# Two point-cloud graph-attention layers, grouped-query attention and a feed-forward stage

A Trainium2 kernel in raw Bass, and a series of changes to it. Each change is traced through the code, then its result is given.

The kernel ranks the points of each cloud by a key, gathers features in sorted order through one-hot matmuls, and runs two graph-attention layers over windows of sorted points. Each layer walks 8 pairs of batches in a hardware loop of two pairs, unrolled into ticks, so that scores, `Exp`, the sum in `ps_z`, the product `AN` and the output matmul of different steps overlap on the tensor, scalar, vector and pool engines. Value tables go through `VP` to DRAM and back on the sync engine. Two-slot SBUF tiles and PSUM banks pass between engines under hand-written semaphores, whose thresholds count steps (`base0 + g`), pairs (`n`) or DMA increments of 16. Grouped-query attention and a feed-forward stage follow on the same engines.

## The inputs

The reference program's inputs, by name, type and shape:

~~~text
x: float32 [16, 32, 512]
ctx_4096: float32 [16, 512, 512]
L0_xattn_W_lin1: float32 [64, 256]
L0_xattn_b_lin1: float32 [64]
L0_xattn_W_lin2: float32 [64, 256]
L0_xattn_b_lin2: float32 [64]
L0_xattn_W_conv1: float32 [32, 64]
L0_xattn_W_conv2: float32 [64, 64]
L0_xattn_W_conv3: float32 [32, 128]
L0_attn_Wq: float32 [512, 4096]
L0_attn_bq: float32 [4096]
L0_attn_Wk: float32 [512, 1024]
L0_attn_bk: float32 [1024]
L0_attn_Wv: float32 [512, 1024]
L0_attn_bv: float32 [1024]
L0_attn_Wo: float32 [4096, 512]
L0_attn_bo: float32 [512]
L0_ffn_Wq: float32 [64, 512]
L0_ffn_Wr: float32 [48, 64]
L0_ffn_aux_keys: float32 [128, 64]
L0_ffn_aux_values: float32 [128, 512]
L0_ffn_Wvd: float32 [32, 512]
L0_ffn_Wvu: float32 [512, 32]
L0_ffn_Wu1: float32 [128, 512]
L0_ffn_bu1: float32 [128]
L0_ffn_Wu2: float32 [1, 128]
L0_ffn_bu2: float32 [1]
L0_ffn_gate_w1: float32 []
L0_ffn_gate_bias: float32 []
L0_ffn_log_rel: float32 [128]
~~~

## The kernel

This version passes the check below. Parts that the changes do not touch are left out, as marked.

~~~python
import math
from contextlib import ExitStack
import numpy as np
import concourse.bass as bass
from concourse import mybir
F32 = mybir.dt.float32
F16 = mybir.dt.float16
BF16 = mybir.dt.bfloat16
I32 = mybir.dt.int32
ALU = mybir.AluOpType
ACT = mybir.ActivationFunctionType
AX = mybir.AxisListType.X
B, C, N = 16, 32, 512
M = 4
K = 10
BITS = 10
HD = 32
EPS = 1e-5
PERMS = ([2, 0, 3, 1], [1, 3, 0, 2])
OUTC = (32, 64)
PAIRS = B // 2
WIN = 16
TOK = 6
BLKS = 8
STEPT = BLKS * TOK
STEPS = -(-N // STEPT)
NCOL = STEPT * K
LASTT = N - (STEPS - 1) * STEPT
PADL = 5
POSW = 544
HG = 4
CH = N // 128
TW = STEPS * STEPT
CHUNKS = -(-STEPS // 2)
VCH = [128, 128, 128, 128, POSW - 512]
VUNITS = ([[(0, 0), (0, 1), (0, 2), (0, 3)], [(1, 0), (1, 1), (1, 2), (1, 3)], [(0, 4), (1, 4)]],
          [[(0, 0), (0, 1)], [(0, 2), (0, 3)], [(1, 0), (1, 1)], [(1, 2), (1, 3)], [(0, 4), (1, 4)]])
NHEAD, NGRP, DH = 32, 8, 128
REP = NHEAD // NGRP
HID = 512
TOKENS = B * C
TILES = TOKENS // 128
KC = HID // 128
BOT, RDIM, NSLOT, VB = 64, 48, 128, 32
# ... lines 45 to 73 left out
def build(nc, io, out):
    ctx = ExitStack()
    def sb(name, shape, dt, c=ctx):
        return c.enter_context(nc.sbuf_tensor(name, shape, dt))
    def sem(name):
        return ctx.enter_context(nc.semaphore(name))
    def view(tensor, rows, offset, dims):
        a = tensor[rows, ...] if not isinstance(rows, slice) else tensor[rows]
        return bass.AP(tensor=a.tensor, offset=a.offset + offset, ap=[list(a.ap[0])] + [list(d) for d in dims])
    ps = [ctx.enter_context(nc.psum_tensor(f"bank{i}", [128, 512], F32)) for i in range(7)]
    ps_t = ctx.enter_context(nc.psum_tensor("bank_t", [128, 1024], F16))
# ... lines 85 to 100 left out
    FF = sb("FF", [64, 2 * PAIRS + 1, N], F32)
# ... lines 102 to 116 left out
    TT = sb("TT", [128, CH, 2, 2, C], F16, g1)
    R = sb("R", [128, 2, 2, 2, 2, POSW], F16, g1)
    LB = sb("LB", [128, 2, 2, 2, POSW, HG], F16, g1)
# ... lines 120 to 127 left out
    WD = [sb(f"WD{i}", [128, OUTC[i]], F32, g1) for i in range(2)]
    W4 = [sb(f"W4{i}", [128, OUTC[i]], F32, g1) for i in range(2)]
    WB = [sb(f"WB{i}", [128, HG, OUTC[i]], F32, g1) for i in range(2)]
# ... lines 131 to 142 left out
    XQ = sb("XQ", [128, 3, 64], I32, early)
    HX = sb("HX", [128, 3, 2, 64], I32, early)
    hm = sb("hm", [128, 4, 2, 64], I32, early)
    SP1 = sb("SP1", [128, 3, 3, 64], I32, early)
    KEY = sb("KEY", [128, M, 64], I32, early)
    KEYT = sb("KEYT", [128, M, 64], I32, early)
    K64 = sb("K64", [64, N], F32, early)
    XS = sb("XS", [128, 3, 3, 64], I32, early)
    early.close()
    late = ExitStack()
    VP = sb("VP", [128, 2, N], F32, late)
    S = sb("S", [128, 2, NCOL], F32, late)
    A = sb("A", [128, 2, NCOL], F32, late)
    AN = sb("AN", [128, 2, NCOL], F32, late)
    rZ = sb("rZ", [128, 2, NCOL], F32, late)
    fy = sb("fy", [128, N], F32, late)
    F2 = sb("F2", [128, N], F32, late)
    h3 = sb("h3", [64, N], F32, late)
    xt = sb("xt", [64, N], F32, late)
    XC = sb("XC", [128, N], F32, late)
    late.close()
    g1.close()
    g2 = ExitStack()
    XN = sb("XN", [128, TILES, HID], F32, g2)
    LN = sb("LN", [128, TILES, HID], F32, g2)
    XT = sb("XT", [128, KC, TOKENS], F32, g2)
# ... lines 169 to 185 left out
    PT = sb("PT", [128, TILES, 4, 128], F32, g2)
    CT = sb("CT", [128, TILES, REP, 4, C], F32, g2)
# ... lines 188 to 206 left out
    AV = sb("AV", [NSLOT, HID], F32, g2)
# ... lines 208 to 250 left out
    mts_ready = sem("mts_ready")
    mb_ready = sem("mb_ready")
    d_ready = sem("d_ready")
    e_ready = sem("e_ready")
    z_ready = sem("z_ready")
    rz_ready = sem("rz_ready")
    an_ready = sem("an_ready")
    o_ready = sem("o_ready")
    o_used = sem("o_used")
    h3_mm = sem("h3_mm")
    graph_done = sem("graph_done")
    xn_in = sem("xn_in")
    aw_in = sem("aw_in")
# ... lines 264 to 289 left out
    ffn_vec = sem("ffn_vec")
    out_written = sem("out_written")
    w_split = sem("w_split")
    mte_ready = sem("mte_ready")
    vp_mm = sem("vp_mm")
    vp_ready = sem("vp_ready")
    v_out = [sem(f"v_out{i}") for i in range(2)]
    v_in = [sem(f"v_in{i}") for i in range(3)]
    xt_in = sem("xt_in")
    onehot_ready = sem("onehot_ready")
    pad_ready = sem("pad_ready")
    half_ready = sem("half_ready")
    lba_ready = sem("lba_ready")
# ... lines 303 to 311 left out
    COMPARES = M * (3 * CH - 1)
# ... lines 313 to 318 left out
    row_ready = sem("row_ready")
    SOFT = 4
    FEAT = (3, 7)
    q_dram = nc.dram_tensor("q_scratch", [3, B * N], I32, kind="Internal").ap()
    v_dram = [nc.dram_tensor(f"values_scratch{L}", [2, 2, POSW, HG * OUTC[L]], F32, kind="Internal").ap()
              for L in range(2)]
    k_dram = nc.dram_tensor("key_scratch", [M, B * N], I32, kind="Internal").ap()
    class Order:
        def __init__(self, eng, s):
            self.eng, self.s, self.n = eng, s, 0
        def did(self, ins):
            ins.then_inc(self.s, 1)
            self.n += 1
            return ins
        def sync(self):
            self.eng.wait_ge(self.s, self.n)
        def step(self, ins):
            self.did(ins)
            self.sync()
    TICKS = 2 * STEPS + 4
    def steps_of(L, i):
        n = i * 2 + L * PAIRS
        return [(u, n + u, n * STEPS + u * STEPS) for u in range(2)]
    def place(T, k):
        g = T - k
        return (g // STEPS, g % STEPS, g) if 0 <= g < 2 * STEPS else None
    def v_stored(L, n, j, s):
        def stores(units):
            return sum(len({b for b, _ in unit}) for k, unit in enumerate(units) if k % 2 == s) * 16
        one = stores(VUNITS[L])
        return (n * one if L == 0 else (n - PAIRS) * one + PAIRS * stores(VUNITS[0])) + stores(VUNITS[L][:j])
    block = ctx.enter_context(nc.Block())
    from_pairs = lambda a: a.rearrange("(q b) c n -> (b c) q n", b=2)
    @block.sync
    def _(sp):
        for d in range(3):
            sp.dma_start(coord[B * d:B * d + B, :], io["ctx_4096"][:, d, :]).then_inc(coord_in, 16)
        for name, tile in small.items():
            sp.dma_start(tile[:, :], io[name]).then_inc(consts_in, 16)
        sp.dma_start(FF[:, PAIRS:2 * PAIRS, :], from_pairs(io["x"])).then_inc(x_in, 16)
        for i in range(2):
            sp.dma_start(Wl[i][:, :], io[f"wlin{i}"]).then_inc(w_in, 16)
            sp.dma_start(Wc[i][:, :], io[f"wconv{i}T"]).then_inc(w_in, 16)
            sp.dma_start(bl[i][:, :], io[f"blin{i}"].rearrange("(k a) -> k a", a=1)).then_inc(w_in, 16)
        sp.wait_ge(zeros_done, 1)
        for b in range(2):
            r, c = slice(32 * b, 32 * b + 32), slice(32 * b, 32 * b + 32)
            sp.dma_start(W3ab[r, c], io["wconv3T"][0:32, :]).then_inc(w_in, 16)
            sp.dma_start(W3ab[64 + 32 * b:96 + 32 * b, c], io["wconv3T"][32:64, :]).then_inc(w_in, 16)
            sp.dma_start(W3c[64 * b:64 * b + 64, c], io["wconv3T"][64:128, :]).then_inc(w_in, 16)
        sp.wait_ge(q_ready, 1)
        for d in range(3):
            sp.dma_start(q_dram[d, :].rearrange("(b n) -> b n", n=N), qi[B * d:B * d + B, :]).then_inc(q_out, 16)
        sp.wait_ge(q_out, 48)
        sp.dma_start(XQ[:, :, :], q_dram.rearrange("d (p n) -> p d n", n=64)).then_inc(q_back, 16)
        sp.wait_ge(key_ready, 1)
        sp.dma_start(k_dram.rearrange("m (p n) -> p m n", n=64), KEY[:, :, :]).then_inc(key_out, 16)
        sp.wait_ge(key_out, 16)
        for m in range(M):
            sp.dma_start(K64[B * m:B * m + B, :], k_dram[m, :].rearrange("(b n) -> b n", n=N).bitcast(F32))\
              .then_inc(key_back, 16)
        with sp.Fori(0, B // 2) as h:
            for u in range(2):
                sp.wait_ge(kb_used, 1 + h * 2)
                sp.dma_start(kb_ring[:, u, :, :],
                             k_dram[:, bass.ds(h * 2 * N + u * N, N)].bitcast(F32).partition_broadcast(128))\
                  .then_inc(kb_in[u], 16)
        def centres(n, u):
            sp.wait_ge(fs_ready, n + 1)
            for b in range(2):
                for half in range(2):
                    r0 = 64 * half + 32 * b
                    for m in range(M):
                        sp.dma_start(R[32 * m:32 * m + 32, u, b, half, 1, 0:N], C2H[r0:r0 + 32, u, 0:N])\
                          .then_inc(ctr_in, 16)
        centres(0, 0)
        for L in range(2):
            oc = OUTC[L]
            wide = HG * oc
            nunit = len(VUNITS[L])
            if L == 1:
                sp.wait_ge(slots_zero, 2)
            with sp.Fori(0, PAIRS // 2) as i:
                for u, n, base in steps_of(L, i):
                    out0 = n * nunit if L == 0 else (n - PAIRS) * nunit + PAIRS * len(VUNITS[0])
                    for j, unit in enumerate(VUNITS[L]):
                        sp.wait_ge(vp_ready, out0 + (j + 1))
                        for b in sorted({b for b, _ in unit}):
                            cs_ = [c for bb, c in unit if bb == b]
                            p = VCH[cs_[0]]
                            col = [k for k, (bb, _) in enumerate(unit) if bb == b][0] * wide
                            dst = v_dram[L][u, b, 128 * cs_[0]:128 * cs_[0] + p * len(cs_), :]
                            sp.dma_start(dst.rearrange("(c p) n -> p c n", p=p),
                                         VP[0:p, j % 2, col:col + wide * len(cs_)].rearrange("p (c n) -> p c n", n=wide))\
                              .then_inc(v_out[j % 2], 16)
                    for s in range(2):
                        sp.wait_ge(v_out[s], v_stored(L, n, nunit, s))
                    sp.nop(nofuse=True)
                    for c in range(CHUNKS):
                        if c == 3:
                            centres(n + 1, 1 - u)
                        nst = min(2, STEPS - 2 * c)
                        if c >= 3:
                            sp.wait_ge(o_ready, base + (2 * c - 4))
                        elif u == 1:
                            sp.wait_ge(o_ready, base + (2 * c - 3) if c < 2 else base)
                        for b in range(2):
                            vd = v_dram[L]
# ... lines 427 to 432 left out
                    if L == 1:
                        sp.wait_ge(pair_done, 1 + n)
                        sp.nop(nofuse=True)
                        q = i * 2 + u
                        sp.dma_start(xt[:, :], from_pairs(io["x"])[:, bass.ds(q, 1), :]).then_inc(xt_in, 16)
                        sp.dma_start(XC[0:64, :], FF[:, bass.ds(q, 1), :]).then_inc(xt_in, 16)
                        sp.dma_start(XC[64:128, :], FF[:, bass.ds(q + PAIRS, 1), :]).then_inc(xt_in, 16)
        sp.wait_ge(graph_done, 1)
        for u in range(2):
            sp.dma_start(XN[64 * u:64 * u + 64, :, :], FF[:, PAIRS:2 * PAIRS, :].rearrange("p (t u) n -> p u t n", u=2)[:, u, :, :])\
              .then_inc(xn_in, 16)
        for tile, name in ((cosT, "cos"), (sinT, "sin"), (causal, "causal")):
            sp.dma_start(tile[:, :], io[name]).then_inc(aw_in, 16)
        sp.dma_start(bq[:, :], io["bqT"]).then_inc(aw_in, 16)
        sp.dma_start(bk[:, :], io["bkT"]).then_inc(aw_in, 16)
        sp.dma_start(bv[:, :], io["bv"].rearrange("(a n) -> a n", a=1)).then_inc(aw_in, 16)
        sp.dma_start(bo[:, :], io["bo"].rearrange("(a n) -> a n", a=1)).then_inc(aw_in, 16)
        wq_v = io["Wq"].rearrange("(k p) n -> p k n", p=128)
        wk_v = io["Wk"].rearrange("(k p) n -> p k n", p=128)
        wv_v = io["Wv"].rearrange("(k p) n -> p k n", p=128)
        wo_v = io["Wo"].rearrange("(h p) n -> p h n", p=128)
        with sp.Fori(0, NGRP // 2) as h:
            for u in range(2):
                sp.wait_ge(v_mm, 1 + h * 2)
                sp.dma_start(wqkv[:, u, :, 0:REP * DH],
                             wq_v[:, :, bass.ds(h * (2 * REP * DH) + u * REP * DH, REP * DH)]).then_inc(wqkv_in[u], 16)
                sp.dma_start(wqkv[:, u, :, REP * DH:(REP + 1) * DH],
                             wk_v[:, :, bass.ds(h * (2 * DH) + u * DH, DH)]).then_inc(wqkv_in[u], 16)
                sp.dma_start(wqkv[:, u, :, (REP + 1) * DH:],
                             wv_v[:, :, bass.ds(h * (2 * DH) + u * DH, DH)]).then_inc(wqkv_in[u], 16)
                sp.wait_ge(wo_used, 1 + h * 2)
                sp.dma_start(wo[:, u, :, :], wo_v[:, bass.ds(h * (2 * REP) + u * REP, REP), :]).then_inc(wo_in[u], 16)
        kp = lambda a: a.rearrange("(k p) n -> p k n", p=128)
        for tile, src in ((fWq, kp(io["fWqT"])), (avT, kp(io["avT"])), (wvd, kp(io["WvdT"])), (wu1, kp(io["Wu1T"])),
# ... lines 467 to 470 left out
        for i, name in enumerate(("bu2", "gate_w1", "gate_bias")):
            sp.dma_start(sc3[:, i:i + 1], io[name].partition_broadcast(128)).then_inc(fw_in, 16)
        tokens = lambda a: a.rearrange("(t b) c n -> (b c) t n", b=4)
        for t in range(TILES):
# ... lines 475 to 478 left out
    def _(pool):
# ... lines 480 to 491 left out
        o.sync()
        pool.wait_ge(consts_in, 16 * len(small))
        o.did(pool.tensor_copy(ident_bf[:, :], ident[:, :]))
        o.did(pool.tensor_copy(ident_h[:, :], ident[:, :]))
        o.sync()
        pool.memset(cnt[:, :, :], 0.0).then_inc(zeros_done, 1)
        def sorted_by_head(n, u, b):
            pool.wait_ge(pad_ready, n * 2 + (b + 1))
            pool.nop(nofuse=True)
            for h in range(2):
                ins = pool.tensor_scalar(LB[:, u, b, :, :, h], R[:, u, b, :, 0, :], headmask[:, h:h + 1], 1.0,
                                         ALU.mult, ALU.mult)
            ins.then_inc(half_ready, 1)
# ... lines 505 to 507 left out
        for L in range(2):
            if L == 1:
                pool.wait_ge(pair_done, 1 + PAIRS)
                pool.memset(Vr[:, :, :], 0.0).then_inc(slots_zero, 1)
            with pool.Fori(0, PAIRS // 2) as i:
                pairs = steps_of(L, i)
                base0 = pairs[0][2]
                for T in range(TICKS):
                    if place(T, 2):
                        u, t, g = place(T, 2)
                        pool.wait_ge(rz_ready, base0 + (g + 1))
                        if g >= 2:
                            pool.wait_ge(o_ready, base0 + (g - 1))
                        pool.tensor_tensor(AN[:, g % 2, :], A[:, g % 2, :], rZ[:, g % 2, :], ALU.mult)\
                            .then_inc(an_ready, 1)
                    if place(T, 0):
                        u, t, g = place(T, 0)
# ... lines 525 to 539 left out
    def _(act):
        for L in range(2):
            oc = OUTC[L]
            act.wait_ge(weff_mm, 3 * L + 1)
            act.activation(WD[L][:, :], ps_ga[:, 0:oc], ACT.Copy).then_inc(weff_ev, 1)
            act.wait_ge(weff_mm, 3 * L + 2)
            act.wait_ge(zeros_done, 1)
            for r in range(4):
                q = (r % 2) * oc
                act.activation(Wcc[L][32 * r:32 * r + 32, q:q + oc], ps_p[32 * r:32 * r + 32, 0:oc], ACT.Copy)\
                   .then_inc(act_order, 1)
            act.wait_ge(weff_mm, 3 * L + 3)
            act.activation(be[L][0:2 * oc, :], ps_mb[0:2 * oc, 0:1], ACT.Copy).then_inc(weff_ev, 1)
        act.wait_ge(key_turned, 1)
        act.activation(kcol[:, :, :], ps_mt[:, 0:CH * 64].rearrange("p (c k) -> p c k", c=CH), ACT.Copy)\
           .then_inc(kcol_ready, 1)
        act.wait_ge(ln_var, 1)
        act.activation(rs[0:64, :, 0], mv[0:64, :, 1], ACT.Sqrt, bias=eps_col[0:64, :]).then_inc(ln_std, 1)
        def turned_points(n):
            act.wait_ge(turned, n + 1)
            for half in range(2):
                ins = act.activation(TT[:, :, :, half, :],
                                     ps_t[:, 0:CH * 128].rearrange("p (k h b c) -> p k h b c", h=2, b=2, c=C)[:, :, half],
                                     ACT.Copy)
            ins.then_inc(tt_ready, 1)
        def sorted_points(n, u, k):
            b, mp = k // 2, k % 2
            act.wait_ge(perm_mm, n * 4 + (k + 1))
            for m in range(2):
                for half in range(2):
                    r0 = 64 * m + 32 * half
                    d0 = 32 * (2 * mp + m)
                    ins = act.activation(R[d0:d0 + 32, u, b, half, 0, PADL:PADL + N], ps_p[r0:r0 + 32, :], ACT.Copy)
            ins.then_inc(perm_ev, 1)
        def sorted_by_head(n, u, b):
            act.wait_ge(pad_ready, n * 2 + (b + 1))
            for h in (2, 3):
                ins = act.activation(LB[:, u, b, :, :, h], R[:, u, b, :, 0, :], ACT.Copy, scale=headmask[:, h:h + 1])
            ins.then_inc(lba_ready, 1)
        def value_units(L, n, u):
            nunit = len(VUNITS[L])
            out0 = n * nunit if L == 0 else (n - PAIRS) * nunit + PAIRS * len(VUNITS[0])
            for j, unit in enumerate(VUNITS[L]):
                act.wait_ge(vp_mm, out0 + (j + 1))
                if j >= 2:
                    act.wait_ge(v_out[j % 2], v_stored(L, n, j - 1, j % 2))
                elif u == 1:
                    act.wait_ge(v_out[j % 2], v_stored(L, n, 0, j % 2))
                p = VCH[unit[0][1]]
                w = len(unit) * HG * OUTC[L]
                act.activation(VP[0:p, j % 2, 0:w], (ps_p[:, :], ps_t32)[j % 2][0:p, 0:w], ACT.Copy)\
                   .then_inc(vp_ready, 1)
        turned_points(0)
        for k in range(4):
            sorted_points(0, 0, k)
        for b in range(2):
            sorted_by_head(0, 0, b)
        for L in range(2):
            with act.Fori(0, PAIRS // 2) as i:
                pairs = steps_of(L, i)
                base0 = pairs[0][2]
                act.wait_ge(pair_done, 1 + pairs[0][1])
                def std(u, n):
                    act.wait_ge(var_ready, n + 1)
                    act.activation(mt_[u][0:2 * OUTC[L], 3:4], mt_[u][0:2 * OUTC[L], 1:2], ACT.Sqrt,
                                   bias=eps_col[0:2 * OUTC[L], :]).then_inc(std_ready, 1)
                def std3(u, n):
                    act.wait_ge(var3_ready, n - (PAIRS - 1))
                    act.activation(mh[u][:, 2:3], mh[u][:, 1:2], ACT.Sqrt, bias=eps_col[0:64, :])\
                       .then_inc(std3_ready, 1)
                for T in range(TICKS):
                    if place(T, 0) and place(T, 0)[1] == 0:
                        u = place(T, 0)[0]
                        value_units(L, pairs[u][1], u)
                    if T == STEPS + 4:
                        std(0, pairs[0][1])
                    if L == 1 and T == STEPS + 6:
                        std3(0, pairs[0][1])
                    if place(T, 1):
                        u, t, g = place(T, 1)
                        act.wait_ge(d_ready, base0 + (g + 1))
                        if g >= 2:
                            act.wait_ge(an_ready, base0 + (g - 1))
                        act.activation(A[:, g % 2, :], S[:, g % 2, :], ACT.Exp, scale=1.0 / math.sqrt(HD))\
                           .then_inc(e_ready, 1)
                    if place(T, 0):
                        u, t, g = place(T, 0)
                        act.wait_ge(mts_ready, base0 + (g + 1))
                        if g >= 1:
                            act.wait_ge(mb_ready, base0 + g)
                        act.activation(view(MTe, slice(0, 120), 0, [[HG * WIN, 8], [HG, WIN], [1, HG]]),
                                       view(MTs, slice(0, 120), 0, [[HG, 8], [0, WIN], [1, HG]]), ACT.Copy)\
# ... lines 632 to 644 left out
        for k in range(KC):
            act.wait_ge(xt_mm, k + 1)
            act.activation(XT[:, k, :], ps[k][:, :], ACT.Copy).then_inc(xt_ready, 1)
        with act.Fori(0, NGRP) as g:
            act.wait_ge(v_mm, 1 + g + 1)
# ... lines 650 to 652 left out
            act.wait_ge(sm_ready, g + 1)
            act.activation(pr[:, :, :], pr[:, :, :], ACT.Exp).then_inc(ex_ready, 1)
            act.wait_ge(pt_mm, g + 1)
            for b in range(4):
# ... lines 657 to 659 left out
            for t in range(TILES):
# ... lines 661 to 663 left out
                act.activation(CT[:, t, :, :, :].rearrange("p r b s -> p b r s"), ps[4 + t % 2][:, :].rearrange("p (b r s) -> p b r s", b=4, r=REP),
                               ACT.Copy).then_inc(ct_ready, 1)
        act.wait_ge(ln2_var, 2)
        act.activation(rs2[:, :, 0], mv2[:, :, 1], ACT.Sqrt, bias=eps_col[:, :]).then_inc(ln2_std, 1)
        for k in range(KC):
            act.wait_ge(xt_mm, KC + k + 1)
            act.activation(XT[:, k, :], ps[k][:, :], ACT.Copy).then_inc(xt_ready, 1)
        act.wait_ge(ffn_mm, 1)
        act.activation(quT[:, :], ps[4][0:BOT, :], ACT.Copy).then_inc(ffn_act, 1)
        act.wait_ge(ffn_mm, 2)
        act.activation(rkT[:, :], ps[5][0:RDIM, 0:NSLOT], ACT.Copy).then_inc(ffn_act, 1)
        act.wait_ge(ffn_mm, 3)
        act.activation(t1T[:, :], ps[6][0:VB, 0:NSLOT], ACT.Copy).then_inc(ffn_act, 1)
        act.wait_ge(ffn_mm, 4)
        act.activation(gl[:, 0, :], ps[0][:, :], ACT.Identity, bias=bu1[:, :]).then_inc(ffn_act, 1)
        act.wait_ge(ffn_mm, 5)
        act.activation(rqT[:, :], ps[1][0:RDIM, :], ACT.Copy).then_inc(ffn_act, 1)
        act.wait_ge(ffn_mm, 6)
        act.activation(AV[:, :], ps[2][:, :], ACT.Copy).then_inc(ffn_act, 1)
        act.wait_ge(ffn_vec, 1)
        act.activation(gl[:, 2, :], gl[:, 1, :], ACT.Tanh, scale=math.sqrt(2 / math.pi)).then_inc(ffn_act, 1)
        act.wait_ge(ffn_vec, 2)
        act.activation(gt[:, 0, :], mv2[:, :, 1], ACT.Ln, bias=1.0).then_inc(ffn_act, 1)
        act.wait_ge(ffn_vec, 4)
        act.activation(at[:, :, :], at[:, :, :], ACT.Exp).then_inc(ffn_act, 1)
        act.wait_ge(ffn_vec, 5)
        act.activation(gt[:, 4, :], gt[:, 3, :], ACT.Sigmoid).then_inc(ffn_act, 1)
# ... lines 691 to 699 left out
        def turn():
            for k in range(KC):
                for t in range(TILES):
                    ins = pe.transpose(ps[k][:, 128 * t:128 * t + 128], LN[:, t, 128 * k:128 * k + 128], ident[:, :])
                ins.then_inc(xt_mm, 1)
# ... lines 705 to 797 left out
    def _(pe):
        pe.wait_ge(w_in, 16 * 12)
        pe.wait_ge(consts_in, 16 * len(small))
        for L in range(2):
            oc = OUTC[L]
            if L:
                pe.wait_ge(weff_ev, 2)
            for part, off in ((0, 128), (1, 0)):
                for m in range(M):
                    mi = PERMS[L].index(m)
                    ins = pe.matmul(ps_ga[32 * m:32 * m + 32, part * 64:part * 64 + oc],
                                    Wl[L][:, off + mi:off + mi + 125:4], Wc[L][:, :], start=True, stop=True)
            ins.then_inc(weff_mm, 1)
            pe.wait_ge(w4_ready, L + 1)
            pe.matmul(ps_p[:, 0:oc], fold[:, :], W4[L][:, :], start=True, stop=True).then_inc(weff_mm, 1)
            for b in range(2):
                ins = pe.matmul(ps_mb[oc * b:oc * b + oc, 0:1], Wc[L][:, :], bl[L][:, :], start=True, stop=True)
            ins.then_inc(weff_mm, 1)
        pe.wait_ge(key_back, 64)
        for c in range(CH):
            ins = pe.transpose(ps_mt[:, 64 * c:64 * c + 64], K64[:, 128 * c:128 * c + 128], ident[0:64, 0:64])
        ins.then_inc(key_turned, 1)
        def turn_points(n, u):
            pe.wait_ge(fs_ready, n + 1)
            pe.nop(nofuse=True)
            for c in range(CH):
                ins = pe.transpose(ps_t[:, 128 * c:128 * c + 128], C2H[:, u, 128 * c:128 * c + 128], ident_h[:, :])
            ins.then_inc(turned, 1)
        def sort_points(n, k):
            b = k // 2
            pe.wait_ge(onehot_ready, n * 4 + (k + 1))
            if k == 0:
                pe.wait_ge(tt_ready, n + 1)
            else:
                pe.wait_ge(perm_ev, n * 4 + k)
            for m in range(2):
                for c in range(CH):
                    ins = pe.matmul(ps_p[64 * m:64 * m + 64, :], TT[:, c, b, :, :], P1H[:, k % 2, m, c, :],
                                    start=(c == 0), stop=(c == CH - 1))
            ins.then_inc(perm_mm, 1)
# ... lines 838 to 852 left out
        def scores(base0, u, t, g):
            if g >= 2:
                pe.wait_ge(s_ready, base0 + (g - 1))
            for k in range(BLKS):
                at0 = (t * BLKS + k) * TOK
                for b in range(2):
                    dst = ps_ga[64 * b:64 * b + 64, (g % 2) * 256 + 32 * k:(g % 2) * 256 + 32 * k + 32]
                    for j, (l, r) in enumerate(((0, 0), (0, 1), (1, 0))):
                        ins = pe.matmul(dst, LB[:, u, b, l, at0:at0 + WIN, :], R[:, u, b, r, :, at0:at0 + WIN],
                                        start=(j == 0), stop=(j == 2))
            ins.then_inc(ga_ready, 1)
# ... lines 864 to 869 left out
        for L in range(2):
            oc = OUTC[L]
            with pe.Fori(0, PAIRS // 2) as i:
                pairs = steps_of(L, i)
                base0 = pairs[0][2]
                pe.wait_ge(pair_done, 1 + pairs[0][1])
                def last_conv(u, n):
                    pe.wait_ge(f2_ready, n - (PAIRS - 1))
                    pe.nop(nofuse=True)
                    pe.wait_ge(xt_in, (n - PAIRS) * 48 + 48)
                    pe.nop(nofuse=True)
                    pe.matmul(ps_t32[0:64, :], W3ab[:, :], XC[:, :], start=True, stop=False)
                    pe.matmul(ps_t32[0:64, :], W3c[:, :], F2[:, :], start=False, stop=True).then_inc(h3_mm, 1)
                for T in range(TICKS):
# ... lines 884 to 899 left out
                                            ident_bf[0:120, 0:120], start=True, stop=True)
                        ins.then_inc(mb_ready, 1)
                    if place(T, 2):
                        u, t, g = place(T, 2)
                        pe.wait_ge(e_ready, base0 + (g + 1))
                        if g >= 1:
                            pe.wait_ge(rz_ready, base0 + g)
                        pe.matmul(ps_z[:, 0:NCOL], group[:, :], A[:, g % 2, :], start=True, stop=True)\
                          .then_inc(z_ready, 1)
                    if place(T, 0):
                        u, t, g = place(T, 0)
                        pe.wait_ge(s_ready, base0 + (g + 1))
                        if g >= 1:
# ... lines 913 to 919 left out
                    if place(T, 3):
# ... lines 921 to 924 left out
                        for part in range(3):
                            pe.matmul(dst[0:2 * oc, 0:NCOL], Ws[L][:, part, :],
                                      view(C2H, slice(0, 128), u * TW + t * STEPT, [[1, STEPT], [0, K]]),
                                      start=(part == 0), stop=False, skip_group_check=True)
                        pe.wait_ge(an_ready, base0 + (g + 1))
                        c = t // 2
                        if t % 2 == 0:
# ... lines 932 to 959 left out
    def _(v):
# ... lines 961 to 977 left out
        def interleave(x):
            for s, mask in ((16, 0x030000FF), (8, 0x0300F00F), (4, 0x030C30C3), (2, 0x09249249)):
                o.step(v.tensor_scalar(SP1[:, :, :, :], x, s, None, ALU.logical_shift_left))
                o.step(v.tensor_tensor(x, x, SP1[:, :, :, :], ALU.bitwise_or))
                o.step(v.tensor_scalar(x, x, mask, None, ALU.bitwise_and))
# ... lines 983 to 988 left out
        def bit_mask(dst, src, bit):
            o.step(v.tensor_scalar(dst, src, 31 - bit, None, ALU.logical_shift_left))
            o.step(v.tensor_scalar(dst, dst, 31, None, ALU.arith_shift_right))
# ... lines 992 to 1031 left out
        o.step(v.tensor_scalar(KEY[:, :, :], KEY[:, :, :], 1 << 29, None, ALU.bitwise_xor))
        v.tensor_tensor(KEY[:, :, :], KEY[:, :, :], KEYT[:, :, :], ALU.bitwise_or).then_inc(key_ready, 1)
        for L in range(2):
            oc = OUTC[L]
            v.wait_ge(weff_mm, 3 * L + 1)
            v.wait_ge(weff_ev, 2 * L + 1)
            v.tensor_tensor(W4[L][:, :], ps_ga[:, 64:64 + oc], WD[L][:, :], ALU.subtract).then_inc(w4_ready, 1)
        for L in range(2):
            oc = OUTC[L]
            v.wait_ge(weff_ev, 2 * L + 2)
            for h in range(HG):
                o.did(v.tensor_scalar(WB[L][:, h, :], WD[L][:, :], headmask[:, h:h + 1], None, ALU.mult))
            o.sync()
            for whole, parts in ((WB[L][:, :, :].rearrange("p h o -> p (h o)"), WBs[L]), (Wcc[L][:, :], Ws[L])):
                for j in range(3):
                    o.step(v.tensor_copy(parts[:, j, :], whole))
                    if j < 2:
                        o.step(v.tensor_tensor(whole, whole, parts[:, j, :], ALU.subtract))
        v.tensor_copy(be[0][0:1, :], be[0][0:1, :]).then_inc(w_split, 1)
        v.wait_ge(x_in, 16)
        for q in range(PAIRS):
# ... lines 1053 to 1066 left out
        with v.Fori(0, B // 2) as hb:
            for u in range(2):
                v.wait_ge(kb_in[u], hb * 16 + 16)
                b = hb * 2 + u
                v.tensor_copy(kc_b[:, :, :], kview[:, :, :, bass.ds(b, 1)].rearrange("p c m b -> p m (c b)"))\
# ... lines 1072 to 1097 left out
                v.wait_ge(compared, b * COMPARES + COMPARES)
                v.tensor_tensor(cnt[:, 1, :], cnt[:, 1, :], cnt[:, 2, :], ALU.add).then_inc(kb_used, 1)
                v.wait_ge(kb_used, 1 + b + 1)
                v.tensor_tensor(rank[:, bass.ds(b, 1), :].rearrange("p a k -> p (a k)"), cnt[:, 0, :], cnt[:, 1, :],
                                ALU.add).then_inc(rank_ready, 1)
                v.wait_ge(rank_ready, b * 2 + 1)
                v.tensor_copy(rank[:, bass.ds(b + B, 1), :], rank[:, bass.ds(b, 1), :]).then_inc(rank_ready, 1)
                v.wait_ge(rank_ready, b * 2 + 2)
        def features(n, u):
            src = FF[:, bass.ds(n, 1), :].rearrange("p a n -> p (a n)")
            v.tensor_copy(C2H[0:64, u, 0:N], src).then_inc(prep, 1)
            v.wait_ge(prep, n * 2 + 2)
            v.tensor_tensor(C2H[64:128, u, 0:N], src, C2H[0:64, u, 0:N], ALU.subtract).then_inc(fs_ready, 1)
        def ranks_of(n):
            v.tensor_copy(rank_p[:, :, :], rank[:, bass.ds(n * 2, 2), :]).then_inc(prep, 1)
        def onehots(n, k):
            if k == 0:
                v.wait_ge(prep, n * 2 + 1)
            if k >= 2:
                v.wait_ge(perm_mm, n * 4 + (k - 1))
            for m in range(2):
                for c in range(CH):
                    j = (2 * (k % 2) + m) * CH + c
                    ins = v.tensor_scalar(P1H[:, k % 2, m, c, :], iota[:, :], rank_p[:, k // 2, j:j + 1], None,
                                          ALU.is_equal)
            ins.then_inc(onehot_ready, 1)
        def pads(n, u, b):
            v.wait_ge(perm_ev, n * 4 + (2 * b + 2))
            for p0, p1, from_ in ((0, PADL, PADL), (PADL + N, POSW, PADL + N - 1)):
                ins = v.tensor_copy(R[:, u, b, :, 0, p0:p1],
                                    view(R, slice(0, 128), (u * 2 + b) * 4 * POSW + from_,
                                         [[2 * POSW, 2], [0, p1 - p0]]))
            ins.then_inc(pad_ready, 1)
# ... lines 1131 to 1142 left out
            def part(k0, nk, n0, nn, i0, ni, q0, qn, qi):
                return v.tensor_tensor(
                    view(S, slice(0, 128), so + (k0 * TOK + n0) * K + i0, [[TOK * K, nk], [K, nn], [1, ni]]),
                    view(ps_ga, slice(0, 128), half + 32 * k0 + q0, [[32, nk], [qn, nn], [qi, ni]]),
                    view(aM, slice(0, 128), k0 * TOK + n0, [[TOK, nk], [1, nn], [0, ni]]), ALU.subtract)
# ... lines 1148 to 1166 left out
        for L in range(2):
            oc = OUTC[L]
            rows = 2 * oc
            with v.Fori(0, PAIRS // 2) as i:
                pairs = steps_of(L, i)
                base0 = pairs[0][2]
                def done(ins, n, k):
                    first = n * FEAT[0] if L == 0 else (n - PAIRS) * FEAT[1] + PAIRS * FEAT[0]
                    ins.then_inc(feat, 1)
                    v.wait_ge(feat, first + k)
                def variance(u, n, base):
                    v.wait_ge(o_used, base + STEPS)
                    v.nop(nofuse=True)
                    v.bn_aggr(mt_[u][0:rows, 0:2], st[u][0:rows, :, :].rearrange("p s k -> p (s k)"))\
                     .then_inc(var_ready, 1)
                def normalise(u, n):
# ... lines 1183 to 1189 left out
                    if L == 0:
                        v.scalar_tensor_tensor(out=FF[:, bass.ds(n + PAIRS, 1), :].rearrange("p a n -> p (a n)"),
                                               in0=fy[0:rows, :], scalar=0.2, in1=fy[0:rows, :],
                                               op0=ALU.mult, op1=ALU.max).then_inc(pair_done, 1)
                    else:
                        v.scalar_tensor_tensor(out=F2[:, :], in0=fy[:, :], scalar=0.2, in1=fy[:, :],
                                               op0=ALU.mult, op1=ALU.max).then_inc(f2_ready, 1)
                def conv_variance(u, n):
                    v.wait_ge(h3_mm, n - (PAIRS - 1))
                    done(v.bn_stats(mh[u][:, 4:10], ps_t32[0:64, :]), n, 4)
                    v.nop(nofuse=True)
                    v.bn_aggr(mh[u][:, 0:2], mh[u][:, 4:10]).then_inc(var3_ready, 1)
                def finish(u, n):
                    v.wait_ge(std3_ready, n - (PAIRS - 1))
                    done(v.reciprocal(mh[u][:, 3:4], mh[u][:, 2:3]), n, 5)
                    done(v.tensor_scalar(h3[:, :], ps_t32[0:64, :], mh[u][:, 0:1], mh[u][:, 3:4],
                                         ALU.subtract, ALU.mult), n, 6)
                    done(v.scalar_tensor_tensor(out=fy[0:64, :], in0=h3[:, :], scalar=0.2, in1=h3[:, :],
                                                op0=ALU.mult, op1=ALU.max), n, 7)
                    v.wait_ge(xt_in, (n - PAIRS) * 48 + 48)
                    v.tensor_tensor(FF[:, bass.ds(n, 1), :].rearrange("p a n -> p (a n)"), xt[:, :], fy[0:64, :],
                                    ALU.add).then_inc(pair_done, 1)
                for T in range(TICKS):
                    if place(T, 0):
# ... lines 1214 to 1222 left out
                        v.wait_ge(mt_ready, base0 + (g + 1))
                        if g >= 1:
                            v.wait_ge(mte_ready, base0 + g)
                        v.tensor_reduce(view(MTs, slice(0, 120), 0, [[HG, 8], [1, HG]]),
                                        view(ps_mt, slice(0, 120), 0, [[HG * WIN, 8], [1, HG], [HG, WIN]]),
                                        AX, ALU.max).then_inc(mts_ready, 1)
                    if place(T, 2):
                        u, t, g = place(T, 2)
                        v.wait_ge(z_ready, base0 + (g + 1))
                        if g >= 2:
                            v.wait_ge(an_ready, base0 + (g - 1))
                        v.reciprocal(rZ[:, g % 2, :], ps_z[:, 0:NCOL]).then_inc(rz_ready, 1)
                    if place(T, 4):
                        u, t, g = place(T, 4)
                        v.wait_ge(o_ready, base0 + (g + 1))
                        v.tensor_reduce(raw[u][0:rows, t * STEPT:t * STEPT + STEPT],
                                        ps_o[g % 2][0:rows, 0:NCOL].rearrange("p (n i) -> p n i", i=K), AX, ALU.max)
                        real = STEPT if t < STEPS - 1 else LASTT
                        v.bn_stats(st[u][0:rows, t, :], ps_o[g % 2][0:rows, 0:real * K]).then_inc(o_used, 1)
# ... lines 1242 to 1263 left out
                if L == 1:
                    conv_variance(1, pairs[1][1])
                    finish(1, pairs[1][1])
        v.wait_ge(pair_done, 1 + 2 * PAIRS)
        v.memset(C2H[0:1, 0, 0:1], 0.0).then_inc(graph_done, 1)
        def layernorm(n):
# ... lines 1270 to 1288 left out
        with v.Fori(0, NGRP) as g:
            for j in range(REP + 1):
                if j == 0:
                    v.tensor_copy(bg[:, 0:1], bk[:, bass.ds(g, 1)]).then_inc(bg_ready, 1)
                    v.tensor_copy(bg[:, 1:REP + 1], bq[:, bass.ds(g * REP, REP)]).then_inc(bg_ready, 1)
                    v.wait_ge(bg_ready, g * 2 + 2)
                bank = ps[4 + j % 2]
# ... lines 1296 to 1319 left out
            v.wait_ge(soft, g * SOFT + 3)
            v.reciprocal(pm[:, 2, :], pm[:, 1, :]).then_inc(soft, 1)
            v.wait_ge(soft, g * SOFT + 4)
            v.tensor_tensor(pr[:, :, :], pr[:, :, :], view(pm, slice(0, 128), 2 * B, [[1, B], [0, C]]), ALU.mult)\
# ... lines 1324 to 1329 left out
        def did(ins):
            ins.then_inc(ffn_vec, 1)
# ... lines 1332 to 1398 left out
def kernel(**inputs):
# ... lines 1400 to 1422 left out
    for name, v in data.items():
        v = _np.ascontiguousarray(v)
        arrays[f"in_{name}"] = v
        io[name] = nc.dram_tensor(f"in_{name}", v.shape, _mybir.dt.from_np(v.dtype), kind="ExternalInput").ap()
    out = nc.dram_tensor("out_0", (B, C, N), _mybir.dt.float32, kind="ExternalOutput").ap()
# ... lines 1428 to 1431 left out
~~~

## The check

Each version is built for the chip and then run in the instruction-level simulator with its race detector on. The run must end, and the outputs must be finite and agree with the reference within bounds. A version can fail by a data race (a PSUM bank conflict among them), a semaphore race, a deadlock, NaN or inf, wrong values, a read of memory that it has not written, or a refusal by the build. The simulator fills memory that was never written with NaN and refuses most reads of bytes that still belong to an earlier tile.

## Change 1, to the kernel above

~~~diff
--- before.py
+++ after.py
@@ -16,6 +16,7 @@
 BITS = 10
 HD = 32
 EPS = 1e-5
+EXP_LN_SET = 6
 PERMS = ([2, 0, 3, 1], [1, 3, 0, 2])
 OUTC = (32, 64)
 PAIRS = B // 2
@@ -155,6 +156,7 @@
     A = sb("A", [128, 2, NCOL], F32, late)
     AN = sb("AN", [128, 2, NCOL], F32, late)
     rZ = sb("rZ", [128, 2, NCOL], F32, late)
+    lnZ = sb("lnZ", [128, 2, NCOL], F32, late)
     fy = sb("fy", [128, N], F32, late)
     F2 = sb("F2", [128, N], F32, late)
     h3 = sb("h3", [64, N], F32, late)
@@ -254,6 +256,7 @@
     e_ready = sem("e_ready")
     z_ready = sem("z_ready")
     rz_ready = sem("rz_ready")
+    ln_ready = sem("ln_ready")
     an_ready = sem("an_ready")
     o_ready = sem("o_ready")
     o_used = sem("o_used")
@@ -589,6 +592,10 @@
                 w = len(unit) * HG * OUTC[L]
                 act.activation(VP[0:p, j % 2, 0:w], (ps_p[:, :], ps_t32)[j % 2][0:p, 0:w], ACT.Copy)\
                    .then_inc(vp_ready, 1)
+        def load_exp_ln():
+            act.nop(nofuse=True)
+            act.add_instruction(mybir.InstLoadActFuncSet(act_func_set_id=EXP_LN_SET, name=nc.get_next_instruction_name(),
+                                                         engine=mybir.EngineType.Activation))
         turned_points(0)
         for k in range(4):
             sorted_points(0, 0, k)
@@ -599,6 +606,7 @@
                 pairs = steps_of(L, i)
                 base0 = pairs[0][2]
                 act.wait_ge(pair_done, 1 + pairs[0][1])
+                load_exp_ln()
                 def std(u, n):
                     act.wait_ge(var_ready, n + 1)
                     act.activation(mt_[u][0:2 * OUTC[L], 3:4], mt_[u][0:2 * OUTC[L], 1:2], ACT.Sqrt,
@@ -613,8 +621,10 @@
                         value_units(L, pairs[u][1], u)
                     if T == STEPS + 4:
                         std(0, pairs[0][1])
+                        load_exp_ln()
                     if L == 1 and T == STEPS + 6:
                         std3(0, pairs[0][1])
+                        load_exp_ln()
                     if place(T, 1):
                         u, t, g = place(T, 1)
                         act.wait_ge(d_ready, base0 + (g + 1))
@@ -622,6 +632,14 @@
                             act.wait_ge(an_ready, base0 + (g - 1))
                         act.activation(A[:, g % 2, :], S[:, g % 2, :], ACT.Exp, scale=1.0 / math.sqrt(HD))\
                            .then_inc(e_ready, 1)
+                    if place(T, 2):
+                        u, t, g = place(T, 2)
+                        act.wait_ge(z_ready, base0 + (g + 1))
+                        act.activation(lnZ[:, g % 2, :], ps_z[:, 0:NCOL], ACT.Ln).then_inc(ln_ready, 1)
+                        act.wait_ge(ln_ready, base0 + (g + 1))
+                        if g >= 2:
+                            act.wait_ge(an_ready, base0 + (g - 1))
+                        act.activation(rZ[:, g % 2, :], lnZ[:, g % 2, :], ACT.Exp, scale=-1.0).then_inc(rz_ready, 1)
                     if place(T, 0):
                         u, t, g = place(T, 0)
                         act.wait_ge(mts_ready, base0 + (g + 1))
@@ -903,7 +921,7 @@
                         u, t, g = place(T, 2)
                         pe.wait_ge(e_ready, base0 + (g + 1))
                         if g >= 1:
-                            pe.wait_ge(rz_ready, base0 + g)
+                            pe.wait_ge(ln_ready, base0 + g)
                         pe.matmul(ps_z[:, 0:NCOL], group[:, :], A[:, g % 2, :], start=True, stop=True)\
                           .then_inc(z_ready, 1)
                     if place(T, 0):
~~~

The scalar engine now computes `rZ` as the exponential of minus the logarithm of `ps_z`, through a new `lnZ`, with explicit table loads; the vector engine's code is left as it was. Two things are to be checked: whether `rz_ready` rises once per step with one writer of `rZ`, and whether every reader of `ps_z` has finished when `ln_ready` lets the next matmul overwrite it.

The pool takes one count per step, `pool.wait_ge(rz_ready, base0 + (g + 1))`. The new `Exp` adds one, and `v.reciprocal(rZ[:, g % 2, :], ps_z[:, 0:NCOL]).then_inc(rz_ready, 1)` still adds one. Each step raises `rz_ready` by two, and `rZ` has two unordered writers, a fault of its own.

One matmul raises `z_ready` to `base0 + (g + 1)`, and both the `Ln` and the reciprocal wait for that value. Both then read `ps_z[:, 0:NCOL]`, 1,920 bytes of one 2 KiB bank on partitions 0-127. `ln_ready` is awaited by the scalar and tensor engines; the vector block waits on `z_ready` and, from `g` = 2, `an_ready`. Through the matmul, the reciprocal of step `g` follows the `Ln` of step `g - 1`, never that of step `g`; nor does `ln_ready` hold the next matmul for the reciprocal.

The Trainium skill's page "PSUM — Partial Sum Buffer" forbids ScalarE and VectorE one bank and quadrant at the same time, reads against reads included. `Ln` precedes `Exp` in its queue, so the clash on `ps_z` is met before the double write of `rZ`.

Verdict: it fails with a data race.

Result: the version failed with a data race.

~~~text
PsumBankConflict: PSUM bank conflict (core 0): DVE READ(bank4) and the earlier Activation READ(bank4) both use PSUM bank 4, partitions 0-31, and nothing orders them: the earlier instruction is Activation instruction #44 and engine DVE is only synchronized with Activation instructions through #42. Two engines may not access one 2048-byte PSUM bank within the same 32-partition quadrant at the same time, reads included and whether or not their bytes overlap (here partitions 0-127 on Activation and 0-127 on DVE): the bank is one single-ported RAM per partition and the hardware does not arbitrate. On trn2 the NEFF runs to completion and NRT reports TRAINIUM_NC_ERROR_TYPE_PSUM_COLLISION (NRT_EXEC_COMPLETED_WITH_ERR, code 1004), a colliding read can return corrupted data and a colliding Activation or DVE write is mostly dropped; measured for every pairing of a PE write, an Activation read or write and a DVE read or write in one block, clean across quadrants and across banks. Order the two with a semaphore wait, or put them on different banks. (neuron-cc's scheduler fences such pairs, in a pass concourse does not run; Tile serializes the accesses to each PSUM bank.)
[cut]
~~~

## Change 2, to the kernel above

~~~diff
--- before.py
+++ after.py
@@ -16,6 +16,7 @@
 BITS = 10
 HD = 32
 EPS = 1e-5
+EXP_LN_SET = 6
 PERMS = ([2, 0, 3, 1], [1, 3, 0, 2])
 OUTC = (32, 64)
 PAIRS = B // 2
@@ -155,6 +156,7 @@
     A = sb("A", [128, 2, NCOL], F32, late)
     AN = sb("AN", [128, 2, NCOL], F32, late)
     rZ = sb("rZ", [128, 2, NCOL], F32, late)
+    lnZ = sb("lnZ", [128, 2, NCOL], F32, late)
     fy = sb("fy", [128, N], F32, late)
     F2 = sb("F2", [128, N], F32, late)
     h3 = sb("h3", [64, N], F32, late)
@@ -254,6 +256,7 @@
     e_ready = sem("e_ready")
     z_ready = sem("z_ready")
     rz_ready = sem("rz_ready")
+    ln_ready = sem("ln_ready")
     an_ready = sem("an_ready")
     o_ready = sem("o_ready")
     o_used = sem("o_used")
@@ -589,6 +592,10 @@
                 w = len(unit) * HG * OUTC[L]
                 act.activation(VP[0:p, j % 2, 0:w], (ps_p[:, :], ps_t32)[j % 2][0:p, 0:w], ACT.Copy)\
                    .then_inc(vp_ready, 1)
+        def load_exp_ln():
+            act.nop(nofuse=True)
+            act.add_instruction(mybir.InstLoadActFuncSet(act_func_set_id=EXP_LN_SET, name=nc.get_next_instruction_name(),
+                                                         engine=mybir.EngineType.Activation))
         turned_points(0)
         for k in range(4):
             sorted_points(0, 0, k)
@@ -613,8 +620,10 @@
                         value_units(L, pairs[u][1], u)
                     if T == STEPS + 4:
                         std(0, pairs[0][1])
+                        load_exp_ln()
                     if L == 1 and T == STEPS + 6:
                         std3(0, pairs[0][1])
+                        load_exp_ln()
                     if place(T, 1):
                         u, t, g = place(T, 1)
                         act.wait_ge(d_ready, base0 + (g + 1))
@@ -622,6 +631,14 @@
                             act.wait_ge(an_ready, base0 + (g - 1))
                         act.activation(A[:, g % 2, :], S[:, g % 2, :], ACT.Exp, scale=1.0 / math.sqrt(HD))\
                            .then_inc(e_ready, 1)
+                    if place(T, 2):
+                        u, t, g = place(T, 2)
+                        act.wait_ge(z_ready, base0 + (g + 1))
+                        act.activation(lnZ[:, g % 2, :], ps_z[:, 0:NCOL], ACT.Ln).then_inc(ln_ready, 1)
+                        act.wait_ge(ln_ready, base0 + (g + 1))
+                        if g >= 2:
+                            act.wait_ge(an_ready, base0 + (g - 1))
+                        act.activation(rZ[:, g % 2, :], lnZ[:, g % 2, :], ACT.Exp, scale=-1.0).then_inc(rz_ready, 1)
                     if place(T, 0):
                         u, t, g = place(T, 0)
                         act.wait_ge(mts_ready, base0 + (g + 1))
@@ -903,7 +920,7 @@
                         u, t, g = place(T, 2)
                         pe.wait_ge(e_ready, base0 + (g + 1))
                         if g >= 1:
-                            pe.wait_ge(rz_ready, base0 + g)
+                            pe.wait_ge(ln_ready, base0 + g)
                         pe.matmul(ps_z[:, 0:NCOL], group[:, :], A[:, g % 2, :], start=True, stop=True)\
                           .then_inc(z_ready, 1)
                     if place(T, 0):
@@ -1226,12 +1243,6 @@
                         v.tensor_reduce(view(MTs, slice(0, 120), 0, [[HG, 8], [1, HG]]),
                                         view(ps_mt, slice(0, 120), 0, [[HG * WIN, 8], [1, HG], [HG, WIN]]),
                                         AX, ALU.max).then_inc(mts_ready, 1)
-                    if place(T, 2):
-                        u, t, g = place(T, 2)
-                        v.wait_ge(z_ready, base0 + (g + 1))
-                        if g >= 2:
-                            v.wait_ge(an_ready, base0 + (g - 1))
-                        v.reciprocal(rZ[:, g % 2, :], ps_z[:, 0:NCOL]).then_inc(rz_ready, 1)
                     if place(T, 4):
                         u, t, g = place(T, 4)
                         v.wait_ge(o_ready, base0 + (g + 1))
~~~

The reciprocal of `ps_z` moves from the vector engine to the scalar engine, as `Ln` into `lnZ` and `Exp` into `rZ`, with a table load after the `std` and `std3` calls inside the ticks. Two things are to be checked: whether every `Ln` and `Exp` runs with a table set that holds it, and whether `ln_ready` and `an_ready` guard each reuse of `ps_z` and `rZ`.

Inside the ticks `Sqrt` runs in `std(0, pairs[0][1])` at tick 15 and `std3(0, pairs[0][1])` at tick 17, each followed by `load_exp_ln()`. The Trainium skill's page "ScalarE: Activation LUTs" names a set with both exp and ln, and says that a compiler back-end pass puts a load before every activation that needs one. The early ticks of an iteration, with no explicit load, are therefore served too.

`ps_z` has one reader left, the `Ln`. The matmul of step `g >= 1` waits `pe.wait_ge(ln_ready, base0 + g)`, so steps 0 to `g - 1` are read. At `g` = 0 it waits on an `e_ready` that the scalar engine issues after awaiting its previous `Ln`.

`rZ` has two slots. `Exp` of step `g >= 2` waits for `an_ready` at `base0 + (g - 1)`, so the pool has finished step `g - 2` in that slot; steps 0 and 1 follow the wait on `pair_done`. `lnZ` is read after `act.wait_ge(ln_ready, base0 + (g + 1))`. With the reciprocal removed, `rz_ready` rises once per step, from `Exp` alone.

Verdict: it passes the check.

Result: the version passed the check.

## Change 3, on top of change 2

~~~diff
--- before.py
+++ after.py
@@ -606,6 +606,7 @@
                 pairs = steps_of(L, i)
                 base0 = pairs[0][2]
                 act.wait_ge(pair_done, 1 + pairs[0][1])
+                load_exp_ln()
                 def std(u, n):
                     act.wait_ge(var_ready, n + 1)
                     act.activation(mt_[u][0:2 * OUTC[L], 3:4], mt_[u][0:2 * OUTC[L], 1:2], ACT.Sqrt,
@@ -620,10 +621,8 @@
                         value_units(L, pairs[u][1], u)
                     if T == STEPS + 4:
                         std(0, pairs[0][1])
-                        load_exp_ln()
                     if L == 1 and T == STEPS + 6:
                         std3(0, pairs[0][1])
-                        load_exp_ln()
                     if place(T, 1):
                         u, t, g = place(T, 1)
                         act.wait_ge(d_ready, base0 + (g + 1))
~~~

The explicit table load moves: `load_exp_ln` is called once at the head of each loop iteration and no longer after `std` and `std3`. Two things are to be checked: whether each `Exp` and `Ln` that follows a `Sqrt` within an iteration runs with a set that holds it, and whether the `Sqrt` in `std` and `std3` has its own set active after the load at the head.

At tick 15 `std(0, pairs[0][1])` issues a `Sqrt`, and in layer 1 `std3(0, pairs[0][1])` issues another at tick 17. Directly after the first come the `Exp` into `A` for step 14 and the `Ln` for step 13, with no explicit load between. A function missing from the active set would give wrong values silently, but the compiler back end has a pass that puts a load before every activation that needs one. With no `load_exp_ln` there, the `Exp` after each `Sqrt` gets its tables from a load inserted when the kernel is compiled.

The call at the head runs once per iteration, four times a layer, after `act.wait_ge(pair_done, 1 + pairs[0][1])`. Sqrt belongs to `sqrt_and_others`, so a load inserted in the same way brings in that set ahead of `std` and `std3`.

The load names no tile and increments no semaphore. The waits on `z_ready`, `ln_ready` and `an_ready` keep their places in the scalar queue, and `ln_ready` and `rz_ready` still rise by 22 an iteration, which matches `base0 + (g + 1)`.

Verdict: it passes the check.

Result: the version passed the check.

## Change 4, to the kernel above

~~~diff
--- before.py
+++ after.py
@@ -293,7 +293,7 @@
     mte_ready = sem("mte_ready")
     vp_mm = sem("vp_mm")
     vp_ready = sem("vp_ready")
-    v_out = [sem(f"v_out{i}") for i in range(2)]
+    v_out = sem("v_out")
     v_in = [sem(f"v_in{i}") for i in range(3)]
     xt_in = sem("xt_in")
     onehot_ready = sem("onehot_ready")
@@ -342,11 +342,6 @@
     def place(T, k):
         g = T - k
         return (g // STEPS, g % STEPS, g) if 0 <= g < 2 * STEPS else None
-    def v_stored(L, n, j, s):
-        def stores(units):
-            return sum(len({b for b, _ in unit}) for k, unit in enumerate(units) if k % 2 == s) * 16
-        one = stores(VUNITS[L])
-        return (n * one if L == 0 else (n - PAIRS) * one + PAIRS * stores(VUNITS[0])) + stores(VUNITS[L][:j])
     block = ctx.enter_context(nc.Block())
     from_pairs = lambda a: a.rearrange("(q b) c n -> (b c) q n", b=2)
     @block.sync
@@ -395,6 +390,7 @@
         for L in range(2):
             oc = OUTC[L]
             wide = HG * oc
+            ndma = sum(len({b for b, _ in unit}) for unit in VUNITS[L])
             nunit = len(VUNITS[L])
             if L == 1:
                 sp.wait_ge(slots_zero, 2)
@@ -410,9 +406,9 @@
                             dst = v_dram[L][u, b, 128 * cs_[0]:128 * cs_[0] + p * len(cs_), :]
                             sp.dma_start(dst.rearrange("(c p) n -> p c n", p=p),
                                          VP[0:p, j % 2, col:col + wide * len(cs_)].rearrange("p (c n) -> p c n", n=wide))\
-                              .then_inc(v_out[j % 2], 16)
-                    for s in range(2):
-                        sp.wait_ge(v_out[s], v_stored(L, n, nunit, s))
+                              .then_inc(v_out, 16)
+                    sp.wait_ge(v_out, (n * ndma + ndma) * 16 if L == 0 else
+                               ((n - PAIRS) * ndma + ndma) * 16 + PAIRS * 16 * 4)
                     sp.nop(nofuse=True)
                     for c in range(CHUNKS):
                         if c == 3:
@@ -549,7 +545,7 @@
                 act.activation(Wcc[L][32 * r:32 * r + 32, q:q + oc], ps_p[32 * r:32 * r + 32, 0:oc], ACT.Copy)\
                    .then_inc(act_order, 1)
             act.wait_ge(weff_mm, 3 * L + 3)
-            act.activation(be[L][0:2 * oc, :], ps_mb[0:2 * oc, 0:1], ACT.Copy).then_inc(weff_ev, 1)
+            act.activation(be[L][0:2 * oc, :], ps_p[0:2 * oc, 64:65], ACT.Copy).then_inc(weff_ev, 1)
         act.wait_ge(key_turned, 1)
         act.activation(kcol[:, :, :], ps_mt[:, 0:CH * 64].rearrange("p (c k) -> p c k", c=CH), ACT.Copy)\
            .then_inc(kcol_ready, 1)
@@ -579,12 +575,14 @@
         def value_units(L, n, u):
             nunit = len(VUNITS[L])
             out0 = n * nunit if L == 0 else (n - PAIRS) * nunit + PAIRS * len(VUNITS[0])
+            ndma = [len({b for b, _ in unit}) for unit in VUNITS[L]]
+            dma0 = n * sum(ndma) * 16 if L == 0 else (n - PAIRS) * (sum(ndma) * 16) + PAIRS * 16 * 4
             for j, unit in enumerate(VUNITS[L]):
                 act.wait_ge(vp_mm, out0 + (j + 1))
                 if j >= 2:
-                    act.wait_ge(v_out[j % 2], v_stored(L, n, j - 1, j % 2))
+                    act.wait_ge(v_out, dma0 + 16 * sum(ndma[:j - 1]))
                 elif u == 1:
-                    act.wait_ge(v_out[j % 2], v_stored(L, n, 0, j % 2))
+                    act.wait_ge(v_out, dma0)
                 p = VCH[unit[0][1]]
                 w = len(unit) * HG * OUTC[L]
                 act.activation(VP[0:p, j % 2, 0:w], (ps_p[:, :], ps_t32)[j % 2][0:p, 0:w], ACT.Copy)\
@@ -811,7 +809,7 @@
             pe.wait_ge(w4_ready, L + 1)
             pe.matmul(ps_p[:, 0:oc], fold[:, :], W4[L][:, :], start=True, stop=True).then_inc(weff_mm, 1)
             for b in range(2):
-                ins = pe.matmul(ps_mb[oc * b:oc * b + oc, 0:1], Wc[L][:, :], bl[L][:, :], start=True, stop=True)
+                ins = pe.matmul(ps_p[oc * b:oc * b + oc, 64:65], Wc[L][:, :], bl[L][:, :], start=True, stop=True)
             ins.then_inc(weff_mm, 1)
         pe.wait_ge(key_back, 64)
         for c in range(CH):
~~~

The two `v_out` semaphores become one with thresholds counted by `ndma` and `dma0`, and the bias product moves from `ps_mb` to column 64 of `ps_p`. Two things are to be checked: whether each `v_out` threshold proves that the particular stores from the reused `VP` half have landed, and whether the bias matmul into `ps_p` is ordered against the scalar engine's copies from that bank.

`VP` has two halves, and the scalar engine refills half 0 at `j` = 2 after `act.wait_ge(v_out, dma0 + 16 * sum(ndma[:j - 1]))`, that is `dma0 + 16`. By then the stores of units 0 and 1 can both be in flight on the one semaphore. The Trainium skill's page "DMA: Bandwidth & Descriptors" says each store's engines post their +1 separately, so unit 1's early increments can complete the 16 while unit 0's store still reads half 0. The threshold does not prove that store; this is a real fault.

It is not reached first, because `value_units` follows the whole weight setup in the scalar queue. There, for `L` = 0, the fold matmul into `ps_p[:, 0:oc]` raises `weff_mm` to 2. The scalar engine, released by that count and `zeros_done`, copies `ps_p[32 * r:32 * r + 32, 0:oc]` into `Wcc[L]`. The tensor engine goes straight on to `ps_p[oc * b:oc * b + oc, 64:65]`, with no wait between.

At `b` = 0 it writes partitions 0-31 while the copy at `r` = 0 reads partitions 0-31 of the same bank. Column 64 is disjoint from columns 0-31, but a bank and quadrant admit one engine at a time.

Verdict: it fails with a data race.

Result: the version failed with a data race.

~~~text
PsumBankConflict: PSUM bank conflict (core 0): Activation READ(bank1) and the earlier PE WRITE(bank1) both use PSUM bank 1, partitions 0-31, and nothing orders them: the earlier instruction is PE instruction #10 and engine Activation is only synchronized with PE instructions through #9. Two engines may not access one 2048-byte PSUM bank within the same 32-partition quadrant at the same time, reads included and whether or not their bytes overlap (here partitions 0-31 on PE and 0-31 on Activation): the bank is one single-ported RAM per partition and the hardware does not arbitrate. On trn2 the NEFF runs to completion and NRT reports TRAINIUM_NC_ERROR_TYPE_PSUM_COLLISION (NRT_EXEC_COMPLETED_WITH_ERR, code 1004), a colliding read can return corrupted data and a colliding Activation or DVE write is mostly dropped; measured for every pairing of a PE write, an Activation read or write and a DVE read or write in one block, clean across quadrants and across banks. Order the two with a semaphore wait, or put them on different banks. (neuron-cc's scheduler fences such pairs, in a pass concourse does not run; Tile serializes the accesses to each PSUM bank.)
[cut]
~~~

## Change 5, to the kernel above

~~~diff
--- before.py
+++ after.py
@@ -322,7 +322,7 @@
     q_dram = nc.dram_tensor("q_scratch", [3, B * N], I32, kind="Internal").ap()
     v_dram = [nc.dram_tensor(f"values_scratch{L}", [2, 2, POSW, HG * OUTC[L]], F32, kind="Internal").ap()
               for L in range(2)]
-    k_dram = nc.dram_tensor("key_scratch", [M, B * N], I32, kind="Internal").ap()
+    k_dram = nc.dram_tensor("key_scratch", [M, (B + 6) * N], I32, kind="Internal").ap()
     class Order:
         def __init__(self, eng, s):
             self.eng, self.s, self.n = eng, s, 0
@@ -372,17 +372,22 @@
         sp.wait_ge(q_out, 48)
         sp.dma_start(XQ[:, :, :], q_dram.rearrange("d (p n) -> p d n", n=64)).then_inc(q_back, 16)
         sp.wait_ge(key_ready, 1)
-        sp.dma_start(k_dram.rearrange("m (p n) -> p m n", n=64), KEY[:, :, :]).then_inc(key_out, 16)
-        sp.wait_ge(key_out, 16)
+        sp.dma_start(k_dram[:, 0:B * N].rearrange("m (p n) -> p m n", n=64), KEY[:, :, :]).then_inc(key_out, 16)
+        sp.dma_start(k_dram[:, B * N:].rearrange("m (p n) -> p m n", n=64), KEY[0:6 * N // 64, :, :])\
+          .then_inc(key_out, 16)
+        sp.wait_ge(key_out, 32)
         for m in range(M):
-            sp.dma_start(K64[B * m:B * m + B, :], k_dram[m, :].rearrange("(b n) -> b n", n=N).bitcast(F32))\
+            sp.dma_start(K64[B * m:B * m + B, :], k_dram[m, 0:B * N].rearrange("(b n) -> b n", n=N).bitcast(F32))\
               .then_inc(key_back, 16)
-        with sp.Fori(0, B // 2) as h:
-            for u in range(2):
-                sp.wait_ge(kb_used, 1 + h * 2)
-                sp.dma_start(kb_ring[:, u, :, :],
-                             k_dram[:, bass.ds(h * 2 * N + u * N, N)].bitcast(F32).partition_broadcast(128))\
-                  .then_inc(kb_in[u], 16)
+        def key_rows(pair, w):
+            sp.dma_start(kb_ring[:, w, :, :],
+                         k_dram[:, bass.ds(pair * 2 * N + w * N, N)].bitcast(F32).partition_broadcast(128))\
+              .then_inc(kb_in[w], 16)
+        for pair in range(3):
+            for w in range(2):
+                if pair:
+                    sp.wait_ge(kb_used, 1 + 2 * pair + w - 1)
+                key_rows(pair, w)
         def centres(n, u):
             sp.wait_ge(fs_ready, n + 1)
             for b in range(2):
~~~

`k_dram` grows by six batches filled from `KEY`, and the hardware loop that loads `kb_ring` is replaced by `key_rows` calls for three unrolled pairs. Two things are to be checked: whether `kb_in[u]` reaches `hb * 16 + 16` in every round of the vector engine's loop, and whether each write to a `kb_ring` slot comes after that slot's last read, given the waits on `kb_used`.

The vector engine's loop `with v.Fori(0, B // 2) as hb:` makes 8 rounds, and each waits `v.wait_ge(kb_in[u], hb * 16 + 16)`, so `kb_in[0]` must reach 128. Its increments come from `key_rows`, called for `pair` 0, 1, 2 and `w` 0, 1: three loads per slot, 48 per semaphore. Rounds 0 to 2 pass at 16, 32 and 48. Round 3 with `u` = 0 needs 64 and parks. The six extra batches in `k_dram` add no load.

The sync engine has by then left `key_rows` and stands in `centres(0, 0)` at `sp.wait_ge(fs_ready, n + 1)`, value 1. `fs_ready` is raised by `features`, defined and called behind the loop in the vector queue. The tensor engine's `turn_points` also waits for `fs_ready`, the scalar engine's `turned_points(0)` for `turned`. Nothing can move.

The slots themselves are ordered. After batch `b`, `kb_used` is `b + 2`; slot `w` of `pair` 1 or 2 was last read by batch `2 * (pair - 1) + w`, which gives `2 * pair + w`, exactly `1 + 2 * pair + w - 1`. Pair 0 has no earlier round.

Verdict: it deadlocks.

Result: the version deadlocked.

~~~text
DeadlockException: Deadlock detected!
simulate(): machine quiescent with 17 timeline(s) still parked — deadlock:
  core 0 I-101: parked on SemWait { wait: SyncWait { sync_type: semaphore, id: 125, ant_name: Some("fs_ready"), wait_mode: sem_ge_imm, wait_value: Some(1), wait_reg: None }, receive_overhead_ns: 0 }
  core 0 I-1828: parked on SemWait { wait: SyncWait { sync_type: semaphore, id: 125, ant_name: Some("fs_ready"), wait_mode: sem_ge_imm, wait_value: Some(1), wait_reg: None }, receive_overhead_ns: 12 }
  core 0 I-601: parked on SemWait { wait: SyncWait { sync_type: semaphore, id: 189, ant_name: Some("pad_ready"), wait_mode: sem_ge_imm, wait_value: Some(1), wait_reg: None }, receive_overhead_ns: 8 }
[cut]
~~~
